# A change to a kernel

A Trainium2 kernel in Tile. Each change is traced through the code before it is run; then its result is given, and at the end why.

## The inputs

The reference program's inputs, by name, type and shape:

~~~text
L0_attn_inputs: float32 [8, 1024, 128]
L0_attn_ln_gamma: float32 [128]
L0_attn_ln_beta: float32 [128]
L0_attn_Wq: float32 [16, 16]
L0_attn_bq: float32 [16]
L0_attn_Wk: float32 [16, 16]
L0_attn_bk: float32 [16]
L0_attn_Wv: float32 [16, 16]
L0_attn_bv: float32 [16]
L0_attn_Wp: float32 [16, 16]
L0_attn_u_bias: float32 [8, 16]
L0_attn_v_bias: float32 [8, 16]
L0_attn_Wo: float32 [128, 128]
L0_attn_bo: float32 [128]
L0_ffn_Wr1: float32 [128, 64]
L0_ffn_br1: float32 [64]
L0_ffn_ln_scale: float32 [64]
L0_ffn_ln_bias: float32 [64]
L0_ffn_Wr2: float32 [64, 8]
L0_ffn_br2: float32 [8]
L0_ffn_W1: float32 [8, 128, 1024]
L0_ffn_b1: float32 [8, 1024]
L0_ffn_W2: float32 [8, 512, 128]
L0_ffn_b2: float32 [8, 128]
~~~

## The kernel

This version passes the check below. Parts that the changes do not touch are left out, as marked.

~~~python
import math
from contextlib import ExitStack
import numpy as np
import concourse.bass as bass
import concourse.bass_types as bass_types
import concourse.tile as tile
from concourse import mybir
from concourse.masks import make_identity
from concourse._compat import with_exitstack
F32 = mybir.dt.float32
BF16 = mybir.dt.bfloat16
I32 = mybir.dt.int32
AF = mybir.ActivationFunctionType
ALU = mybir.AluOpType
AX = mybir.AxisListType
PSUM = bass.MemoryType.PSUM
P = 128
NB, S, D = 8, 1024, 128
H, DH = 8, 16
HG = 4
NG = H // HG
NT = S // P
NTT = NB * NT
QB = 512
NQ = S // QB
TQ = QB // P
NE, FF = 8, 512
NFC = FF // P
DR = 64
BT = 256
HB = BT // P
# ... lines 32 to 43 stand in the diff
def _constants():
    div = np.exp(np.arange(0, D, 2, dtype=np.float32) * np.float32(-math.log(10000.0) / D))
    w = div.astype(np.float64)
    cst = np.zeros((P, C_END))
    tab = np.zeros((NG, P, 3, S))
    tab_u = np.zeros((NG, P, S))
    tab[:, :, 0] = 1.0
    pos = np.arange(S, dtype=np.float64)
    for j in range(HG):
        r = 32 * j
        cst[r + DH:r + 32, C_ONE] = 1.0
        cst[r:r + DH, C_BLK + r:C_BLK + r + 32] = 1.0
    for h in range(H):
# ... lines 57 to 60 left out
        for f in range(DH // 2):
            wf = w[DH // 2 * h + f]
            a, b = DH * h + 2 * f, DH * h + 2 * f + 1
            ra, rb = 32 * j + DH + 2 * f, 32 * j + DH + 2 * f + 1
            base = C_RPAD + 256 * g
            cst[a, base + ra] = cst[b, base + rb] = 1.0
            cst[a, base + P + rb] = cst[b, base + P + ra] = 1.0
            tab[g, [ra, rb], 0] = np.cos(pos * wf)
            tab[g, ra, 1] = np.sin(pos * wf)
            tab[g, rb, 1] = -np.sin(pos * wf)
            tab[g, ra, 2] = np.sin((pos + S - 1) * wf)
            tab[g, rb, 2] = np.cos((pos + S - 1) * wf)
            tab_u[g, ra] = np.sin((pos - 1) * wf)
            tab_u[g, rb] = np.cos((pos - 1) * wf)
# ... lines 75 to 78 left out
    rev = np.tile(NE - np.arange(NE), (P, 1))
    out = {"cst": cst, "tab": tab, "tab_u": tab_u, "lt": np.triu(np.ones((P, P)), 1), "rep": rep, "rev": rev}
    return {k: np.ascontiguousarray(v, dtype=np.float32) for k, v in out.items()}
def _units(qc):
    d0 = qc * TQ
    out = []
    for kt in range(NT):
        if kt >= d0 + TQ:
            out.append(([(1, kt, 0, QB)], [(2, 0, QB - 1, QB)] if kt == d0 + TQ else []))
        elif kt < d0:
            out.append(([(0, kt, 0, QB)], []))
    for i in range(TQ + 1):
        c = i * P
        pieces, cuts = [], []
        if i > 0:
            pieces.append((1, d0 + i - 1, 0, c))
            cuts.append((1, c, max(c - P - 1, 0), c))
        if i < TQ:
            pieces.append((0, d0 + i, c, QB))
            cuts.append((0, c, c, c + P))
        out.append((pieces, cuts))
    return out
@with_exitstack
def kernel_body(ctx: ExitStack, tc: tile.TileContext, a: dict, out: bass.AP):
    nc = tc.nc
    x_v = a["inputs"].rearrange("b (n p) e -> p (b n) e", p=P)
    out_v = out.rearrange("b (n p) e -> p (b n) e", p=P)
    keep = ctx.enter_context(tc.tile_pool(name="keep", bufs=1))
    dram = ctx.enter_context(tc.tile_pool(name="dram", bufs=1, space=bass.MemoryType.DRAM))
# ... lines 108 to 115 stand in the diff
    nc.gpsimd.memset(ones, 1.0)
    wr1_sb = keep.tile([P, DR], F32, name="wr1_sb")
    wr2_sb = keep.tile([DR, NE], F32, name="wr2_sb")
    lns = keep.tile([DR, 2], F32, name="lns")
    lt = keep.tile([P, P], F32, name="lt")
    rev = keep.tile([P, NE], F32, name="rev")
    rows_bc = keep.tile([P, DR + NE], F32, name="rows_bc")
# ... lines 123 to 132 stand in the diff
            nc.vector.tensor_tensor(s, r, r, ALU.mult)
            nc.vector.tensor_tensor(s, s, v, ALU.mult)
            nc.vector.tensor_scalar(s, s, -0.5, 1.5, ALU.mult, ALU.add)
            nc.vector.tensor_tensor(r, r, s, ALU.mult)
    def moments(pool, mv, src, n):
        st = pool.tile([P, 6], F32, name=f"st_{n}", tag="bnst")
        nc.vector.bn_stats(st, src)
# ... lines 140 to 145 stand in the diff
        ps_ms = at.enter_context(tc.tile_pool(name="ps_ms", bufs=1, space=PSUM))
        ps_av = at.enter_context(tc.tile_pool(name="ps_av", bufs=1, space=PSUM))
        def bank(name):
            return ps_ms.tile([P, QB], F32, name=name, tag="ms")
        gb = acst.tile([P, 2], F32, name="gb")
        blk = acst.tile([P, P], F32, name="blk")
        nc.scalar.dma_start(blk, a["cst"][:, C_BLK:C_BLK + P])
        kus = [acst.tile([P, S], F32, name=f"ku{g}") for g in range(NG)]
        identb = acst.tile([P, P], BF16, name="identb")
        make_identity(nc, identb)
        mu = acst.tile([P, P + 1], BF16, name="mu")
        nc.gpsimd.memset(mu, 0.0)
        nc.gpsimd.affine_select(out=mu, in_=mu, compare_op=ALU.is_ge, fill=BIG, base=-2,
                                pattern=[[1, P + 1]], channel_multiplier=-1)
        wide = acst.tile([P, (2 * TQ - 1) * P], F32, name="wide")
        nc.gpsimd.memset(wide, 0.0)
        dg = wide[:, (TQ - 1) * P:TQ * P]
        nc.gpsimd.affine_select(out=dg, in_=dg, compare_op=ALU.is_ge, fill=BIG, base=0,
                                pattern=[[-1, P]], channel_multiplier=1)
# ... lines 165 to 170 stand in the diff
            nc.vector.memset(blkb[32 * j:32 * j + 3, 32 * j:32 * j + 32], 1.0)
        spl = [acst.tile([P, TQ, P], BF16, name=f"spl{k}") for k in range(2)]
        for t in spl:
            nc.vector.memset(t, 0.0)
        wk_p = [acst.tile([P, HG, 32], F32, name=f"wk_p{g}") for g in range(NG)]
        wv_p = [acst.tile([P, HG, 32], F32, name=f"wv_p{g}") for g in range(NG)]
        wo_p = [acst.tile([P, D], F32, name=f"wo_p{g}") for g in range(NG)]
        wc = [acst.tile([P, 2, P], F32, name=f"wc{g}") for g in range(NG)]
        bias = [acst.tile([P, 4], F32, name=f"bias{g}") for g in range(NG)]
        with tc.tile_pool(name="setup", bufs=1) as sp:
            cst = sp.tile([P, C_BLK], F32, name="cst")
            nc.scalar.dma_start(cst, a["cst"][:, 0:C_BLK])
            small = sp.tile([DH, 4, DH], F32, name="small")
            for i, n in enumerate(("Wq", "Wk", "Wv", "Wp")):
                nc.scalar.dma_start(small[:, i, :], a[n])
            sb = sp.tile([DH, 3], F32, name="sb")
            for i, n in enumerate(("bq", "bk", "bv")):
                nc.scalar.dma_start(sb[:, i:i + 1], a[n].rearrange("(p o) -> p o", o=1))
            rep = sp.tile([DH, P], F32, name="rep")
            nc.scalar.dma_start(rep, a["rep"])
            uv = sp.tile([P, 2], F32, name="uv")
# ... lines 192 to 195 left out
            row = sp.tile([1, DR + NE], F32, name="row")
            nc.scalar.dma_start(row[:, 0:DR], a["br1"].rearrange("(o p) -> o p", o=1))
            nc.scalar.dma_start(row[:, DR:], a["br2"].rearrange("(o p) -> o p", o=1))
            for g in range(NG):
                nc.vector.memset(wo_p[g], 0.0)
                for j in range(HG):
                    h = HG * g + j
                    nc.scalar.dma_start(wo_p[g][32 * j:32 * j + DH, :], a["Wo"][DH * h:DH * h + DH, :])
                nc.scalar.dma_start(kus[g], a["tab_u"][g])
            nc.scalar.dma_start(wo_p[0][DH:DH + 1, :], a["bo"].rearrange("(o p) -> o p", o=1))
            nc.gpsimd.dma_start(wr1_sb, a["Wr1"])
            nc.gpsimd.dma_start(wr2_sb, a["Wr2"])
            for i, n in enumerate(("ln_scale", "ln_bias")):
# ... lines 209 to 214 stand in the diff
            rp = sp.tile([P, 67], F32, name="rp")
            nc.vector.tensor_copy(rp, pr[:, 0:67])
            pb = bank("pb")
            nc.tensor.matmul(pb[:, 0:DR + NE], lhsT=ones[0:1, :], rhs=row, start=True, stop=True)
            nc.vector.tensor_copy(rows_bc, pb[:, 0:DR + NE])
            def blocks(dst, i, h0, n):
                nc.vector.tensor_tensor(
                    dst,
                    rp[:, DH * i:DH * i + DH].unsqueeze(1).to_broadcast([P, n, DH]),
                    cst[:, C_BM + h0:C_BM + h0 + n].unsqueeze(2).to_broadcast([P, n, DH]),
                    ALU.mult,
                )
            wq_p = [sp.tile([P, HG, 32], F32, name=f"wq_p{g}") for g in range(NG)]
# ... lines 228 to 231 left out
            wq_b = sp.tile([P, H, DH], F32, name="wq_b")
            blocks(wq_b, 0, 0, H)
            wp_b = sp.tile([P, H, DH], F32, name="wp_b")
            blocks(wp_b, 3, 0, H)
            pt = bank("pt")
            nc.tensor.transpose(pt[:, 0:P], wq_b.rearrange("p h d -> p (h d)"), ident)
            wqT = sp.tile([P, P], F32, name="wqT")
            nc.vector.tensor_copy(wqT, pt[:, 0:P])
            bcol = sp.tile([P, 2], F32, name="bcol")
            nc.vector.tensor_tensor(bcol, uv, rp[:, 64:65].to_broadcast([P, 2]), ALU.add)
            for g in range(NG):
                ppad = cst[:, C_PPAD + P * g:C_PPAD + P * g + P]
                pg = bank(f"pg{g}")
                nc.tensor.matmul(pg[:, 0:2 * P], lhsT=wp_b.rearrange("p h d -> p (h d)"),
                                 rhs=cst[:, C_RPAD + 256 * g:C_RPAD + 256 * g + 256], start=True, stop=True)
                gm = sp.tile([P, 2, P], F32, name=f"gm{g}")
                nc.vector.tensor_copy(gm.rearrange("p k c -> p (k c)"), pg[:, 0:2 * P])
                pm = bank(f"pm{g}")
                nc.tensor.matmul(pm[:, 0:2 * P], lhsT=wqT, rhs=gm.rearrange("p k c -> p (k c)"), start=True, stop=True)
                nc.vector.tensor_copy(wc[g].rearrange("p k c -> p (k c)"), pm[:, 0:2 * P])
                nc.vector.tensor_tensor(wc[g][:, 0, :], wc[g][:, 0, :], wq_p[g].rearrange("p j c -> p (j c)"), ALU.add)
                pc = bank(f"pc{g}")
                for k in range(2):
                    nc.tensor.matmul(pc[:, k:k + 1], lhsT=gm[:, k, :], rhs=bcol[:, 1:2], start=True, stop=(k == 1))
                    if k == 0:
                        nc.tensor.matmul(pc[:, k:k + 1], lhsT=ppad, rhs=bcol[:, 0:1], start=False, stop=True)
# ... lines 258 to 278 stand in the diff
        blocks_ = [(b, g, qc) for b in range(NB) for g in range(NG) for qc in range(NQ)]
        units = [_units(qc) for qc in range(NQ)]
        NU = len(units[0])
        a_units = [("own", TQ - 1)] + [("oth", t) for t in range(TQ)] + [("dia", 0)] + [("own", t) for t in range(TQ - 1)]
        def flat(t):
# ... lines 284 to 289 stand in the diff
            yield "free"
            xts[b] = xt = ap1.tile([P, S], F32, name=f"xT{b}", tag="xT")
            for hf in range(NQ):
                pt = bank(f"xt{b}_{hf}")
                for n in range(TQ):
                    nc.tensor.transpose(pt[:, n * P:(n + 1) * P], xn[:, hf * TQ + n, :], ident)
                nc.scalar.activation(xt[:, hf * QB:(hf + 1) * QB], pt, AF.Identity, bias=gb[:, 1:2], scale=gb[:, 0:1])
                yield
        def keys(b, g, s):
            u, xt, ku, bs = f"{b}_{g}", xts[b], kus[g], bias[g]
            tbs = []
            for hf in range(NQ):
                tb = ap2.tile([P, 3, QB], F32, name=f"tb{u}_{hf}", tag="tb")
                nc.sync.dma_start(tb, a["tab"][g][:, :, hf * QB:hf * QB + QB])
                tbs.append(tb)
            z = ap2.tile([P, S + 1], F32, name=f"z{u}", tag="z")
            zu = ap2.tile([P, S], F32, name=f"zu{u}", tag="zu")
            kl = ap2.tile([P, S + 1], F32, name=f"kl{u}", tag="kl")
            s.update(zs=(z, zu), ks=(kl, ku))
            for t in (z, kl):
                nc.vector.memset(t[:, S:S + 1], 0.0)
            yield "free"
            for hf in range(NQ):
                c, tb = slice(hf * QB, hf * QB + QB), tbs[hf]
                ts = []
                for k in range(2):
                    pq = bank(f"pq{u}_{hf}_{k}")
                    nc.tensor.matmul(pq, lhsT=wc[g][:, k, :], rhs=xt[:, c], start=True, stop=True)
                    t = ap1.tile([P, QB], F32, name=f"t{k}{u}_{hf}", tag=f"t{k}")
                    nc.vector.scalar_tensor_tensor(t, pq, bs[:, k:k + 1], tb[:, k, :], ALU.add, ALU.mult)
                    ts.append(t)
                    if k == 0:
                        yield
                nc.gpsimd.tensor_tensor(z[:, c], ts[0], ts[1], ALU.add)
                yield
                pk = bank(f"pk{u}_{hf}")
                nc.tensor.matmul(pk, lhsT=flat(wk_p[g]), rhs=xt[:, c], start=True, stop=True)
                nc.scalar.activation(kl[:, c], pk, AF.Identity, bias=bs[:, 2:3])
                nc.gpsimd.tensor_tensor(kl[:, c], kl[:, c], tb[:, 2, :], ALU.add)
                if hf == 0:
                    yield
            for j in range(HG):
                r, e = 32 * j, 32 * j + DH
                nc.sync.dma_start(ku[r:e, :], kl[r:e, 0:S])
                nc.sync.dma_start(zu[r:e, :], z[r:e, 0:S])
                nc.sync.dma_start(zu[e:r + 32, :], z[e:r + 32, 1:S + 1])
            yield
        def values(b, g, s):
# ... lines 338 to 347 left out
            for hf in range(NQ):
                pt = bank(f"vt{u}_{hf}")
# ... lines 350 to 354 left out
        def band(n):
            b, g, qc = blocks_[n]
# ... lines 357 to 367 left out
            pt = bank(f"pbt{n}").rearrange("p (t c) -> p t c", c=P)
# ... lines 369 to 376 left out
        def pieces_a(n, k):
            qc = blocks_[n][2]
# ... lines 379 to 386 left out
        def pieces_b(n, k):
            qc = blocks_[n][2]
            return [(up, kt * P, qc * QB + c0, c1 - c0, c0) for up, kt, c0, c1 in units[qc][k][0]]
        def products(work):
            lists = []
            for j, ps, (n, k), byq, begun, more in work:
                b, g, qc = blocks_[n]
# ... lines 394 to 399 left out
            for i in range(max(len(l) for l in lists)):
                for l in lists:
                    if i < len(l):
                        j, ps, lhs, rhs, l0, r0, w, c0, first, final = l[i]
# ... lines 404 to 435 left out
        def cut(n, k):
            px = pxs[n, k]
            for up, c, lo, hi in units[blocks_[n][2]][k][1]:
# ... lines 439 to 441 left out
                elif up:
                    nc.gpsimd.affine_select(out=w, in_=w, compare_op=ALU.is_ge, fill=0.0, base=c - P - 2 - lo,
                                            pattern=[[0, HG], [-1, hi - lo]], channel_multiplier=1)
                else:
                    nc.gpsimd.affine_select(out=w, in_=w, compare_op=ALU.is_ge, fill=0.0, base=0,
                                            pattern=[[0, HG], [1, hi - lo]], channel_multiplier=-1)
        def shifts(n):
# ... lines 449 to 458 left out
            pt = ps_ms.tile([P, QB], BF16, name=f"mt{n}", tag="ms")
# ... lines 460 to 463 left out
            yield
        def weigh(n, k):
            b, g, qc = blocks_[n]
            va, px = state[b, g]["va"], pxs.pop((n, k))
            if k == 0:
                avs[n] = ps_av.tile([P, QB], F32, name=f"av{n}", tag="av")
            for up, kt, c0, c1 in units[qc][k][0]:
# ... lines 471 to 473 left out
        def beside(n):
            b, g, qc = blocks_[n]
            q0 = qc * QB
            pm = bank(f"pm{n}")
            nc.tensor.matmul(pm, lhsT=blkb, rhs=mts[n], start=True, stop=True)
            eb = ap2.tile([P, QB], F32, name=f"eb{n}", tag="eb")
            nc.vector.tensor_tensor(eb, pm, bands.pop(n)[0], ALU.add)
            nc.scalar.activation(eb, eb, AF.Exp)
            nc.gpsimd.tensor_tensor(eb, eb, state[b, g]["vt"][:, q0 + 1:q0 + 1 + QB], ALU.mult)
            ebs[n] = eb
            yield
        def close(n):
            b, g, qc = blocks_[n]
            cx = ap1.tile([P, QB], F32, name=f"cx{n}", tag="cx")
            nc.vector.tensor_tensor(cx, avs.pop(n), ebs.pop(n), ALU.add)
            yield
            pn = bank(f"pn{n}").rearrange("p (t c) -> p t c", c=P)
            for t in range(TQ):
                nc.tensor.transpose(pn[:, t, :], cx[:, t * P:(t + 1) * P], ident)
            rd = ap1.tile([P, TQ, HG], F32, name=f"rd{n}", tag="rd")
            nc.vector.reciprocal(rd, pn.rearrange("p t (j x) -> p t j x", x=32)[:, :, :, DH])
            rx = ap1.tile([P, TQ * HG, 32], F32, name=f"rx{n}", tag="rx")
            nc.gpsimd.tensor_copy(rx, flat(rd).unsqueeze(2).to_broadcast([P, TQ * HG, 32]))
            yield
            pr_ = bank(f"pr{n}")
            for t in range(TQ):
                nc.tensor.transpose(pr_[:, t * P:(t + 1) * P], flat(rx[:, t * HG:(t + 1) * HG, :]), ident)
            nc.vector.tensor_tensor(cx, cx, pr_, ALU.mult)
            yield
            po = bank(f"po{n}").rearrange("p (n e) -> p n e", e=D)
            for t in range(TQ):
                nc.tensor.matmul(po[:, t, :], lhsT=cx[:, t * P:(t + 1) * P], rhs=wo_p[g], start=True, stop=True)
            t0 = b * NT + qc * TQ
            nc.vector.tensor_tensor(xall[:, t0:t0 + TQ, :], po, xall[:, t0:t0 + TQ, :], ALU.add)
            yield
# ... lines 509 to 521 stand in the diff
        for m, (b, g) in enumerate(groups):
            state[b, g] = {}
            t0 = 2 * NU * m
            if m > 0:
                if g == 0:
                    add(t0 - 2 * NU + 3, t0 - 9, 2, prepare, b)
                add(t0 - NU + 2, t0 - 2, 1, keys, b, g, state[b, g])
                add(t0 - NU + 7, t0 + 6, 1, values, b, g, state[b, g])
        for n in range(len(blocks_)):
            t0 = NU * n
            add(t0 + 2, t0 + 6, 3, band, n)
            add(t0 + LAG_B + 2, t0 + LAG_B + 8, 1, beside, n)
        def run(gen):
            for _ in gen:
                pass
        with tc.manual_schedule():
            run(prepare(0))
# ... lines 539 to 546 stand in the diff
                ready = [e for e in live if e[1] <= h]
                if full and len(ready) < 2 and not any(e[0] <= h // 2 for e in ready):
                    return
                ready.sort(key=lambda e: e[0])
                for e in ready:
                    e[1] = h + e[2]
                    did = next(e[3], "end")
                    if did == "end":
                        live.remove(e)
                    if did is None:
                        break
            def now(t, lag):
                return divmod(t - lag, NU) if lag <= t < total + lag else None
            free, soon = [0, 1], [2, 3, 4, 5]
            begun = {}
            for t in range(last):
                ua, ub = now(t, 0), now(t, LAG_B)
                if ua and ua[1] == 0:
                    mx[ua[0]] = [ap2.tile([P, TQ, HG], F32, name=f"{m}{ua[0]}", tag=m) for m in ("own", "oth")]
                    mx[ua[0]].append(ap2.tile([P, HG, TQ], F32, name=f"dia{ua[0]}", tag="dia"))
                for half in range(2):
                    ja, jb = ((0, 1), (2, 3)) if half == 0 else ((2, 3), (0, 1))
                    kb = free
# ... lines 570 to 572 left out
                    if ub:
                        pb_ = [begun.pop(k) if k in begun else scores(k) for k in kb]
# ... lines 575 to 594 left out
                    free, soon = rest, kb + ka
                    if half == 0:
                        w = now(t, LAG_W)
                        if w:
                            weigh(*w)
                            if w[1] == NU - 1:
                                cl = close(w[0])
                                next(cl)
                                live.append([t + 8, 2 * t + 2, 2, cl])
                    elif ua and ua[1] == NU - 1:
                        sh = shifts(ua[0])
# ... lines 606 to 721 stand in the diff
            return t
        KB = REG // BT
        steps = tab([[0, NE], [BT, KB]], "steps")
        eid = tab([[REG, NE]], "eid")
# ... lines 726 to 731 stand in the diff
        nc.vector.tensor_tensor(tk, cnt.unsqueeze(2).to_broadcast([P, NE, KB]), steps, ALU.is_gt)
        nblk = rk.tile([P, NE], F32, name="nblk")
        nc.vector.tensor_reduce(nblk, tk, AX.X, ALU.add)
        ends = rk.tile([P, NE], F32, name="ends")
        nc.vector.tensor_copy(ends[:, 0:1], nblk[:, 0:1])
        for e in range(1, NE):
            nc.vector.tensor_tensor(ends[:, e:e + 1], ends[:, e - 1:e], nblk[:, e:e + 1], ALU.add)
        done = rk.tile([P, NBLK, NE], F32, name="done")
        tmp = rk.tile([P, NBLK, NE], F32, name="tmp")
        eb_ = rk.tile([P, NBLK], F32, name="eb_")
        kb = rk.tile([P, NBLK], F32, name="kb")
        cb = rk.tile([P, NBLK], F32, name="cb")
        def wide_(t):
            return t.unsqueeze(1).to_broadcast([P, NBLK, NE])
        nc.vector.tensor_tensor(done, wide_(ends), bi, ALU.is_le)
        nc.vector.tensor_reduce(eb_, done, AX.X, ALU.add)
        nc.vector.tensor_tensor(done, done, wide_(nblk), ALU.mult)
        nc.vector.tensor_reduce(kb, done, AX.X, ALU.add)
        nc.vector.tensor_tensor(kb, bi[:, :, 0], kb, ALU.subtract)
        nc.vector.tensor_tensor(tmp, eb_.unsqueeze(2).to_broadcast([P, NBLK, NE]), ee, ALU.is_equal)
        nc.vector.tensor_tensor(tmp, tmp, wide_(cnt), ALU.mult)
        nc.vector.tensor_reduce(cb, tmp, AX.X, ALU.add)
        nc.vector.tensor_scalar(kb, kb, float(BT), None, ALU.mult)
        rel = rk.tile([P, NBLK, HB], F32, name="rel")
        ok = rk.tile([P, NBLK, HB], F32, name="ok")
        def halves(t):
            return t.unsqueeze(2).to_broadcast([P, NBLK, HB])
        nc.vector.tensor_tensor(rel, inrow, halves(kb), ALU.add)
        nc.vector.tensor_tensor(ok, rel, halves(cb), ALU.is_lt)
        unused = tab([[BT, NBLK], [1, HB]], "unused", NPAIR, HB)
        nc.vector.scalar_tensor_tensor(unused, ok, 0.0, unused, ALU.is_equal, ALU.mult)
        nc.vector.tensor_copy(yoff, unused)
        nc.vector.scalar_tensor_tensor(kb, eb_, float(REG), kb, ALU.mult, ALU.add)
        nc.vector.tensor_scalar(brow[:, 1, :], kb, float(NE * REG), None, ALU.min)
        nc.vector.tensor_scalar(brow[:, 0, :], eb_, float(NE - 1), float(P), ALU.min, ALU.mult)
    wp = ctx.enter_context(tc.tile_pool(name="wp", bufs=WBUFS))
    xp = ctx.enter_context(tc.tile_pool(name="xp", bufs=XBUFS))
    f2 = ctx.enter_context(tc.tile_pool(name="f2", bufs=2))
    f3 = ctx.enter_context(tc.tile_pool(name="f3", bufs=3))
    ps_h = ctx.enter_context(tc.tile_pool(name="ps_h", bufs=4, space=PSUM))
# ... lines 772 to 778 stand in the diff
                order.enter_context(tc.issue_after(issued[-2].ins))
            row = nc.sync.value_load(brow[0:1, k, i:i + 1], min_val=0, max_val=most)
        rows = src[bass.ds(row, n), :]
        if n > P:
            rows = rows.rearrange("(p r) x -> p (r x)", p=P)
        issued.append(nc.sync.dma_start(to, rows))
    def fetch_rows(i):
        xb = xp.tile([P, HB, XW], F32, name=f"xb{i}", tag="xb")
        fetch(xb.rearrange("p r x -> p (r x)"), xs, 1, i, NE * REG, BT)
        return xb
    def fetch_weights(i):
# ... lines 790 to 792 left out
    def turn_in(i, xb):
        pt = ps_x.tile([P, BT], F32, name=f"xp{i}", tag="x")
        for k in range(HB):
            nc.tensor.transpose(pt[:, k * P:(k + 1) * P], xb[:, k, 0:D], ident)
        xt = f2.tile([P, BT], F32, name=f"xt{i}", tag="xt")
        nc.vector.tensor_copy(xt, pt)
        return xt
    W2_0, B1_0 = 2 * FF, 2 * FF + NFC * D
    B2_0 = B1_0 + 2 * NFC
    def hidden(i, wb, xt):
        gt = f2.tile([P, NFC, BT], F32, name=f"gt{i}", tag="gt")
        for c in range(NFC):
            ph = ps_h.tile([P, 2, BT], F32, name=f"h{i}_{c}", tag="h")
            nc.tensor.matmul(ph[:, 1, :], lhsT=wb[:, FF + c * P:FF + (c + 1) * P], rhs=xt, start=True, stop=True)
            nc.tensor.matmul(ph[:, 0, :], lhsT=wb[:, c * P:(c + 1) * P], rhs=xt, start=True, stop=True)
            gl = f3.tile([P, BT], F32, name=f"gl{i}_{c}", tag="gl")
            nc.scalar.activation(gl, ph[:, 1, :], AF.Gelu_apprx_tanh, bias=wb[:, B1_0 + NFC + c:B1_0 + NFC + c + 1])
            nc.vector.scalar_tensor_tensor(gt[:, c, :], ph[:, 0, :], wb[:, B1_0 + c:B1_0 + c + 1], gl, ALU.add, ALU.mult)
        return gt
    def result(i, wb, xb, gt):
        y = ps_y.tile([P, BT], F32, name=f"y{i}", tag="y")
        for c in range(NFC):
            nc.tensor.matmul(y, lhsT=wb[:, W2_0 + c * D:W2_0 + (c + 1) * D], rhs=gt[:, c, :], start=(c == 0), stop=(c == NFC - 1))
        yb = f2.tile([P, BT], F32, name=f"yb{i}", tag="yb")
        nc.scalar.activation(yb, y, AF.Identity, bias=wb[:, B2_0:B2_0 + 1])
        return i, xb, yb
    def send(i, xb, yb):
        pt = ps_t.tile([P, HB, D], F32, name=f"yp{i}", tag="t")
        for k in range(HB):
            nc.tensor.transpose(pt[:, k, :], yb[:, k * P:(k + 1) * P], ident)
        yo = f3.tile([P, HB, D], F32, name=f"yo{i}", tag="yo")
# ... lines 824 to 848 left out
    for b in range(NB):
        sl = slice(b * NT, (b + 1) * NT)
        yk = []
        for k in range(2):
            t = fin.tile([P, NT, D], F32, name=f"yk{b}_{k}", tag=f"yk{k}")
            r0 = k * NB * S + b * S
# ... lines 855 to 867 left out
    return np.concatenate(parts, axis=2).reshape(NE * P, WW)
# ... lines 869 to 886 left out
~~~

## The check

Each version is built for the chip and then run in the instruction-level simulator with its race detector on. The run must end, and the outputs must be finite and agree with the reference within bounds. A version can fail by a data race, a semaphore race, a deadlock, NaN or inf, wrong values, a read of memory that it has not written, or a refusal by the build. The simulator fills memory that was never written with NaN and refuses most reads of bytes that still belong to an earlier tile. Tile gives a tile its slot at its first write; tiles of one tag take their slots in the order in which the code first writes them, while other ready work may be reordered; a deadlock over slots is found when the kernel is built.

## Change 1, to the kernel above

~~~diff
--- before.py
+++ after.py
@@ -32,12 +32,12 @@
 WBUFS, XBUFS = 4, 7
 NPAIR = 2 * NB * S
 NBLK = NPAIR // BT + NE - 1
-REG = NB * S
+REG = NB * S + BT
 XW = D + 2
 WW = 2 * FF + NFC * D + 2 * NFC + 1
 SCALE = 1.0 / math.sqrt(D)
 BIG = -1.0e30
-PBUFS = 4
+PBUFS = 3
 C_PPAD, C_RPAD = 0, 256
 C_BM, C_ONE, C_BLK = 768, 776, 777
 C_END = 905
@@ -108,8 +108,7 @@
     xs = dram.tile([NE * REG + BT, XW], F32, name="xs")
     ys = dram.tile([NPAIR + NBLK * BT, D], F32, name="ys")
     xall = keep.tile([P, NTT, D], F32, name="xall")
-    for b in range(NB):
-        nc.sync.dma_start(xall[:, b * NT:(b + 1) * NT, :], x_v[:, b * NT:(b + 1) * NT, :])
+    nc.sync.dma_start(xall[:, 0:NT, :], x_v[:, 0:NT, :])
     ident = keep.tile([P, P], F32, name="ident")
     make_identity(nc, ident)
     ones = keep.tile([P, P], F32, name="ones")
@@ -123,10 +122,14 @@
     mv1 = keep.tile([P, NTT, 2], F32, name="mv1")
     mv2 = keep.tile([P, NTT, 2], F32, name="mv2")
     r1 = keep.tile([P, NTT], F32, name="r1")
-    def rsqrt(pool, r, var, eps, tag):
-        v = pool.tile([P, NTT], F32, name=f"rv_{tag}", tag="rs_v")
+    offs = keep.tile([P, NE], F32, name="offs")
+    dsts = keep.tile([P, NTT, 2], I32, name="dsts")
+    zero = keep.tile([P, HB * XW], F32, name="zero")
+    def rsqrt(pool, r, var, eps):
+        n = var.shape[1]
+        v = pool.tile([P, n], F32, name="rs_v", tag=f"rs_v{n}")
+        s = pool.tile([P, n], F32, name="rs_s", tag=f"rs_s{n}")
         nc.vector.tensor_scalar(v, var, float(eps), None, ALU.add)
-        s = pool.tile([P, NTT], F32, name=f"rs_{tag}", tag="rs_s")
         nc.vector.tensor_scalar(s.bitcast(I32), v.bitcast(I32), 1, None, ALU.logical_shift_right)
         nc.vector.tensor_scalar(r.bitcast(I32), s.bitcast(I32), -1.0, 1597463007.0, ALU.mult, ALU.add)
         for _ in range(4):
@@ -140,6 +143,10 @@
         nc.vector.bn_aggr(mv[:, n, :], st)
     def col(mv, k):
         return mv[:, :, k:k + 1].rearrange("p n o -> p (n o)")
+    xs_v = bass_types.dram_disjoint_views(xs, 2 * NTT)
+    nc.vector.memset(zero, 0.0)
+    nc.gpsimd.iota(dsts, pattern=[[P, NTT], [NB * S, 2]], base=0, channel_multiplier=1)
+    nc.gpsimd.iota(offs, pattern=[[REG, NE]], base=0, channel_multiplier=0, allow_small_or_imprecise_dtypes=True)
     with ExitStack() as at:
         acst = at.enter_context(tc.tile_pool(name="acst", bufs=1))
         sct = [at.enter_context(tc.tile_pool(name=f"ps_s{k}", bufs=1, space=PSUM)) for k in range(6)]
@@ -165,6 +172,7 @@
         nc.vector.tensor_copy(wide[:, TQ * P:TQ * P + 1], mu[:, P:P + 1])
         onesb = acst.tile([P, P], BF16, name="onesb")
         nc.vector.memset(onesb, 1.0)
+        ltb = acst.tile([P, P], BF16, name="ltb")
         blkb = acst.tile([P, P], BF16, name="blkb")
         nc.vector.memset(blkb, 0.0)
         for j in range(HG):
@@ -209,6 +217,12 @@
                 nc.gpsimd.dma_start(lns[:, i:i + 1], a[n].rearrange("(p o) -> p o", o=1))
             nc.gpsimd.dma_start(lt, a["lt"])
             nc.gpsimd.dma_start(rev, a["rev"])
+            nc.gpsimd.dma_start(xs[NE * REG:NE * REG + BT, :].rearrange("(p r) x -> p (r x)", p=P), zero)
+            nc.gpsimd.dma_start(ys[NPAIR:NPAIR + P, :], zero[:, 0:D])
+            nc.vector.tensor_scalar(wr2_sb, wr2_sb, 0.5, None, ALU.mult)
+            nc.vector.tensor_copy(ltb, lt)
+            for b in range(1, NB):
+                nc.scalar.dma_start(xall[:, b * NT:(b + 1) * NT, :], x_v[:, b * NT:(b + 1) * NT, :])
             pr = bank("pr")
             nc.tensor.matmul(pr[:, 0:64], lhsT=rep, rhs=small.rearrange("p w d -> p (w d)"), start=True, stop=True)
             nc.tensor.matmul(pr[:, 64:67], lhsT=rep, rhs=sb, start=True, stop=True)
@@ -258,21 +272,6 @@
                 nc.tensor.matmul(pc[:, 2:4], lhsT=ppad, rhs=rp[:, 65:67], start=True, stop=True)
                 nc.vector.tensor_copy(bias[g], pc[:, 0:4])
                 nc.vector.tensor_tensor(bias[g][:, 3:4], bias[g][:, 3:4], cst[:, C_ONE:C_ONE + 1], ALU.add)
-            for n in range(NTT):
-                moments(sp, mv1, xall[:, n, :], n)
-            var2 = sp.tile([P, NTT], F32, name="var2")
-            r1b = sp.tile([P, NTT], F32, name="r1b")
-            rsqrt(sp, r1, col(mv1, 1), 1e-5, "a")
-            nc.vector.tensor_tensor(var2, r1, r1, ALU.mult)
-            nc.vector.tensor_tensor(var2, var2, col(mv1, 1), ALU.mult)
-            rsqrt(sp, r1b, var2, 1e-5, "b")
-            nc.vector.tensor_tensor(r1, r1, r1b, ALU.mult)
-        zero = acst.tile([P, 4 * XW], F32, name="zero")
-        nc.vector.memset(zero, 0.0)
-        nc.gpsimd.dma_start(ys[NPAIR:NPAIR + P, :], zero[:, 0:D])
-        nc.gpsimd.dma_start(xs[NE * REG:, :].rearrange("(p r) x -> p (r x)", p=P), zero[:, 0:HB * XW])
-        for r0 in range(0, NE * REG, 4 * P):
-            nc.gpsimd.dma_start(xs[r0:r0 + 4 * P, :].rearrange("(p r) x -> p (r x)", p=P), zero)
         ap1 = at.enter_context(tc.tile_pool(name="ap1", bufs=1))
         ap2 = at.enter_context(tc.tile_pool(name="ap2", bufs=2))
         app = at.enter_context(tc.tile_pool(name="app", bufs=PBUFS))
@@ -284,6 +283,18 @@
             return t.rearrange("p j c -> p (j c)")
         def prepare(b):
             sl = slice(b * NT, (b + 1) * NT)
+            for n in range(b * NT, (b + 1) * NT):
+                moments(rk, mv1, xall[:, n, :], n)
+                if n % 2:
+                    yield "free"
+            var, var2 = col(mv1, 1)[:, sl], rk.tile([P, NT], F32, name=f"var2{b}", tag="var2")
+            rb = rk.tile([P, NT], F32, name=f"rb{b}", tag="rb")
+            rsqrt(rk, r1[:, sl], var, 1e-5)
+            nc.vector.tensor_tensor(var2, r1[:, sl], r1[:, sl], ALU.mult)
+            nc.vector.tensor_tensor(var2, var2, var, ALU.mult)
+            yield "free"
+            rsqrt(rk, rb, var2, 1e-5)
+            nc.vector.tensor_tensor(r1[:, sl], r1[:, sl], rb, ALU.mult)
             xn = ap1.tile([P, NT, D], F32, name=f"xn{b}", tag="xn")
             nc.gpsimd.tensor_tensor(xn, xall[:, sl, :], col(mv1, 0)[:, sl].unsqueeze(2).to_broadcast([P, NT, D]), ALU.subtract)
             nc.gpsimd.tensor_tensor(xn, xn, r1[:, sl].unsqueeze(2).to_broadcast([P, NT, D]), ALU.mult)
@@ -509,13 +520,116 @@
             if g == NG - 1:
                 for t in range(t0, t0 + TQ):
                     moments(ap2, mv2, xall[:, t, :], t)
+                routes.append(route(b, qc))
             yield "free"
+        def route(b, qc):
+            u, t0 = f"{b}_{qc}", b * NT + qc * TQ
+            sl = slice(t0, t0 + TQ)
+            def small(name, shape, dt=F32):
+                return rk.tile([P] + shape, dt, name=f"{name}{u}", tag=name)
+            rw = ap2.tile([P, TQ, 2, XW], F32, name=f"rw{u}", tag="rw")
+            xn = rw[:, :, 0, 0:D]
+            r2 = small("r2", [TQ])
+            rsqrt(rk, r2, col(mv2, 1)[:, sl], 1e-5)
+            nc.gpsimd.tensor_tensor(xn, xall[:, sl, :], col(mv2, 0)[:, sl].unsqueeze(2).to_broadcast([P, TQ, D]), ALU.subtract)
+            nc.gpsimd.tensor_tensor(xn, xn, r2.unsqueeze(2).to_broadcast([P, TQ, D]), ALU.mult)
+            nc.vector.tensor_copy(rw[:, :, :, D + 1:XW].bitcast(I32), dsts[:, sl, :].unsqueeze(3))
+            yield "free"
+            nc.scalar.copy(rw[:, :, 1, 0:D], xn)
+            pt = bank(f"yt{u}")
+            for n in range(TQ):
+                nc.tensor.transpose(pt[:, n * P:(n + 1) * P], rw[:, n, 0, 0:D], ident)
+            xlT = ap1.tile([P, QB], F32, name=f"xlT{u}", tag="xlT")
+            nc.scalar.copy(xlT, pt)
+            yield
+            ph = bank(f"ph{u}")[:, 0:TQ * DR].rearrange("p (n k) -> p n k", k=DR)
+            for n in range(TQ):
+                nc.tensor.matmul(ph[:, n, :], lhsT=xlT[:, n * P:(n + 1) * P], rhs=wr1_sb, start=True, stop=True)
+            hs = small("hs", [TQ, DR])
+            mvh = small("mvh", [TQ, 2])
+            nc.vector.tensor_tensor(hs, ph, rows_bc[:, 0:DR].unsqueeze(1).to_broadcast([P, TQ, DR]), ALU.add)
+            yield
+            for n in range(TQ):
+                moments(rk, mvh, hs[:, n, :], n)
+            rh = small("rh", [TQ])
+            rsqrt(rk, rh, col(mvh, 1), 1e-6)
+            nc.gpsimd.tensor_tensor(hs, hs, col(mvh, 0).unsqueeze(2).to_broadcast([P, TQ, DR]), ALU.subtract)
+            nc.gpsimd.tensor_tensor(hs, hs, rh.unsqueeze(2).to_broadcast([P, TQ, DR]), ALU.mult)
+            yield "free"
+            pt = bank(f"ht{u}")
+            for n in range(TQ):
+                nc.tensor.transpose(pt[0:DR, n * P:(n + 1) * P], hs[:, n, :], ident)
+            hT = ap1.tile([DR, QB], F32, name=f"hT{u}", tag="hT")
+            nc.scalar.activation(hT, pt[0:DR, :], AF.Identity, bias=lns[:, 1:2], scale=lns[:, 0:1])
+            th = ap1.tile([DR, QB], F32, name=f"th{u}", tag="th")
+            nc.gpsimd.tensor_tensor(th, hT, hT, ALU.mult)
+            nc.gpsimd.tensor_scalar(th, th, 0.044715, 1.0, ALU.mult, ALU.add)
+            nc.gpsimd.tensor_tensor(th, th, hT, ALU.mult)
+            nc.scalar.activation(th, th, AF.Tanh, scale=0.7978845608028654)
+            yield
+            nc.vector.scalar_tensor_tensor(hT, th, 1.0, hT, ALU.add, ALU.mult)
+            yield "free"
+            pl = bank(f"pl{u}")[:, 0:TQ * NE].rearrange("p (n k) -> p n k", k=NE)
+            for n in range(TQ):
+                nc.tensor.matmul(pl[:, n, :], lhsT=hT[:, n * P:(n + 1) * P], rhs=wr2_sb, start=True, stop=True)
+            lg = small("lg", [TQ, NE])
+            nc.vector.tensor_tensor(lg, pl, rows_bc[:, DR:].unsqueeze(1).to_broadcast([P, TQ, NE]), ALU.add)
+            yield
+            def over(t):
+                return t.unsqueeze(2).to_broadcast([P, TQ, NE])
+            ex, tt = small("ex", [TQ, NE]), small("tt", [TQ, NE])
+            ss = [small(f"s{k}", [TQ, NE]) for k in range(2)]
+            top = small("top", [TQ])
+            ms = [small(f"m{k}", [TQ]) for k in range(2)]
+            nc.vector.tensor_reduce(top, lg, AX.X, ALU.max)
+            nc.vector.tensor_tensor(lg, lg, over(top), ALU.subtract)
+            nc.scalar.activation(ex, lg, AF.Exp)
+            yield "free"
+            def first(sel, src, m):
+                nc.vector.tensor_reduce(m, src, AX.X, ALU.max)
+                nc.vector.tensor_tensor(tt, src, over(m), ALU.is_equal)
+                nc.vector.tensor_tensor(tt, tt, rev.unsqueeze(1).to_broadcast([P, TQ, NE]), ALU.mult)
+                nc.vector.tensor_reduce(top, tt, AX.X, ALU.max)
+                nc.vector.tensor_tensor(sel, tt, over(top), ALU.is_equal)
+            first(ss[0], ex, ms[0])
+            nc.vector.scalar_tensor_tensor(lg, ss[0], -4.0, ex, ALU.mult, ALU.add)
+            first(ss[1], lg, ms[1])
+            sel = small("sel", [TQ + 1, NE], BF16)
+            nc.vector.tensor_tensor(sel[:, 0:TQ, :], ss[0], ss[1], ALU.add)
+            nc.vector.memset(sel[:, TQ:TQ + 1, :], 0.0)
+            nc.vector.tensor_tensor(top, ms[0], ms[1], ALU.add)
+            nc.vector.reciprocal(top, top)
+            for k in range(2):
+                nc.vector.tensor_tensor(rw[:, :, k, D:D + 1], ms[k].unsqueeze(2), top.unsqueeze(2), ALU.mult)
+            yield "free"
+            pr = bank(f"rank{u}")[:, 0:(TQ + 1) * NE].rearrange("p (n k) -> p n k", k=NE)
+            nc.tensor.matmul(pr[:, 0:TQ, :], lhsT=ltb, rhs=sel[:, 0:TQ, :], start=True, stop=False)
+            nc.tensor.matmul(pr[:, TQ, :], lhsT=ltb, rhs=sel[:, TQ, :], start=False, stop=False)
+            for n in range(TQ):
+                nc.tensor.matmul(pr[:, n + 1:TQ + 1, :], lhsT=onesb,
+                                 rhs=sel[:, n:n + 1, :].to_broadcast([P, TQ - n, NE]), start=False, stop=(n == TQ - 1))
+            pos, at_ = small("pos", [TQ + 1, NE]), small("at", [TQ, NE])
+            nc.vector.tensor_tensor(pos, pr, offs.unsqueeze(1).to_broadcast([P, TQ + 1, NE]), ALU.add)
+            nc.vector.tensor_copy(offs, pos[:, TQ, :])
+            slot = ap2.tile([P, TQ, 2], I32, name=f"slot{u}", tag="slot")
+            for k in range(2):
+                nc.vector.tensor_tensor(at_, pos[:, 0:TQ, :], ss[k], ALU.mult)
+                nc.vector.tensor_reduce(top, at_, AX.X, ALU.add)
+                nc.vector.tensor_copy(slot[:, :, k], top)
+            yield
+            for n in range(TQ):
+                for k in range(2):
+                    nc.gpsimd.indirect_dma_start(
+                        xs_v[2 * (t0 + n) + k], bass.IndirectOffsetOnAxis(ap=slot[:, n, k:k + 1], axis=0),
+                        rw[:, n, k, :], None)
+                    yield "free"
         xts, state, bands, mx, mts, pxs, avs, ebs = {}, {}, {}, {}, {}, {}, {}, {}
         groups = [(b, g) for b in range(NB) for g in range(NG)]
         ap3 = at.enter_context(tc.tile_pool(name="ap3", bufs=3))
+        rk = at.enter_context(tc.tile_pool(name="rk", bufs=1))
         LAG_B, LAG_W = NU + 1, NU + 3
         total = len(blocks_) * NU
-        last = total + LAG_W + 12
+        last = total + LAG_W
         side = []
         def add(slot, due, gap, make, *args):
             side.append((2 * slot, due, gap, make, args))
@@ -539,8 +653,10 @@
             run(keys(0, 0, state[0, 0]))
             run(values(0, 0, state[0, 0]))
             side.sort(key=lambda e: e[0])
-            live = []
+            live, routes = [], []
             def aside(h, full):
+                if routes and not any(e[0] > last for e in live):
+                    live.append([last + 1, h + 1, 1, routes.pop(0)])
                 while side and side[0][0] <= h:
                     _, due, gap, make, args = side.pop(0)
                     live.append([due, h, gap, make(*args)])
@@ -606,116 +722,17 @@
                         next(sh)
                         live.append([0, 2 * t + 2, 1, sh])
                     aside(2 * t + half, half == 0)
-            assert not live and not side
+            h = 2 * last
+            while live or side or routes:
+                aside(h, False)
+                h += 1
+    issued = []
     fp = ctx.enter_context(tc.tile_pool(name="fp", bufs=1))
-    xs_v = bass_types.dram_disjoint_views(xs, 2 * NTT)
     ys_v = bass_types.dram_disjoint_views(ys, NBLK * HB)
     brow = fp.tile([P, 2, NBLK], I32, name="brow")
     yoff = fp.tile([P, NBLK, HB], I32, name="yoff")
     with ExitStack() as ro:
-        rk = ro.enter_context(tc.tile_pool(name="rk", bufs=1))
-        r2p = ro.enter_context(tc.tile_pool(name="r2p", bufs=2))
-        ps_w = ro.enter_context(tc.tile_pool(name="ps_w", bufs=2, space=PSUM))
-        ps_n = ro.enter_context(tc.tile_pool(name="ps_n", bufs=2, space=PSUM))
-        rows = rk.tile([P, NTT, 2, XW], F32, name="rows")
-        dsts = rk.tile([P, NTT, 2], I32, name="dsts")
-        nc.gpsimd.iota(dsts, pattern=[[P, NTT], [NB * S, 2]], base=0, channel_multiplier=1)
-        nc.vector.tensor_copy(rows[:, :, :, D + 1:XW].bitcast(I32), dsts.unsqueeze(3))
-        ltb = rk.tile([P, P], BF16, name="ltb")
-        nc.vector.tensor_copy(ltb, lt)
-        onesb = rk.tile([P, P], BF16, name="onesb")
-        nc.gpsimd.memset(onesb, 1.0)
-        offs = rk.tile([P, NE], F32, name="offs")
-        nc.gpsimd.iota(offs, pattern=[[REG, NE]], base=0, channel_multiplier=0, allow_small_or_imprecise_dtypes=True)
-        r2 = rk.tile([P, NTT], F32, name="r2")
-        rsqrt(rk, r2, col(mv2, 1), 1e-5, "c")
-        hs = rk.tile([P, NTT, DR], F32, name="hs")
-        mvh = rk.tile([P, NTT, 2], F32, name="mvh")
-        for b in range(NB):
-            sl = slice(b * NT, (b + 1) * NT)
-            xn = rows[:, sl, 0, 0:D]
-            nc.gpsimd.tensor_tensor(xn, xall[:, sl, :], col(mv2, 0)[:, sl].unsqueeze(2).to_broadcast([P, NT, D]), ALU.subtract)
-            nc.gpsimd.tensor_tensor(xn, xn, r2[:, sl].unsqueeze(2).to_broadcast([P, NT, D]), ALU.mult)
-            nc.vector.tensor_copy(rows[:, sl, 1, 0:D], xn)
-            pt = ps_w.tile([P, S], F32, name=f"yt{b}", tag="w")
-            for n in range(NT):
-                nc.tensor.transpose(pt[:, n * P:(n + 1) * P], rows[:, b * NT + n, 0, 0:D], ident)
-            xlT = r2p.tile([P, S], F32, name=f"xlT{b}", tag="xlT")
-            nc.scalar.copy(xlT, pt)
-            ph = ps_n.tile([P, NT, DR], F32, name=f"ph{b}", tag="n")
-            for n in range(NT):
-                nc.tensor.matmul(ph[:, n, :], lhsT=xlT[:, n * P:(n + 1) * P], rhs=wr1_sb, start=True, stop=True)
-            nc.vector.tensor_tensor(hs[:, sl, :], ph, rows_bc[:, 0:DR].unsqueeze(1).to_broadcast([P, NT, DR]), ALU.add)
-            for n in range(b * NT, (b + 1) * NT):
-                moments(r2p, mvh, hs[:, n, :], n)
-        rh = rk.tile([P, NTT], F32, name="rh")
-        rsqrt(rk, rh, col(mvh, 1), 1e-6, "d")
-        lg = rk.tile([P, NTT, NE], F32, name="lg")
-        for b in range(NB):
-            sl = slice(b * NT, (b + 1) * NT)
-            hb = hs[:, sl, :]
-            nc.gpsimd.tensor_tensor(hb, hb, col(mvh, 0)[:, sl].unsqueeze(2).to_broadcast([P, NT, DR]), ALU.subtract)
-            nc.gpsimd.tensor_tensor(hb, hb, rh[:, sl].unsqueeze(2).to_broadcast([P, NT, DR]), ALU.mult)
-            pt = ps_w.tile([P, S], F32, name=f"ht{b}", tag="w")
-            for n in range(NT):
-                nc.tensor.transpose(pt[0:DR, n * P:(n + 1) * P], hs[:, b * NT + n, :], ident)
-            hT = r2p.tile([DR, S], F32, name=f"hT{b}", tag="hT")
-            nc.scalar.activation(hT, pt[0:DR, :], AF.Gelu_apprx_tanh, bias=lns[:, 1:2], scale=lns[:, 0:1])
-            pl = ps_n.tile([P, NT, NE], F32, name=f"pl{b}", tag="n")
-            for n in range(NT):
-                nc.tensor.matmul(pl[:, n, :], lhsT=hT[:, n * P:(n + 1) * P], rhs=wr2_sb, start=True, stop=True)
-            nc.vector.tensor_tensor(lg[:, sl, :], pl, rows_bc[:, DR:].unsqueeze(1).to_broadcast([P, NT, NE]), ALU.add)
-        def over(t):
-            return t.unsqueeze(2).to_broadcast([P, NTT, NE])
-        revb = rev.unsqueeze(1).to_broadcast([P, NTT, NE])
-        ex = rk.tile([P, NTT, NE], F32, name="ex")
-        tt = rk.tile([P, NTT, NE], F32, name="tt")
-        ss = [rk.tile([P, NTT, NE], F32, name=f"s{k}") for k in range(2)]
-        top = rk.tile([P, NTT], F32, name="top")
-        ms = [rk.tile([P, NTT], F32, name=f"m{k}") for k in range(2)]
-        nc.vector.tensor_reduce(top, lg, AX.X, ALU.max)
-        nc.vector.tensor_tensor(lg, lg, over(top), ALU.subtract)
-        nc.scalar.activation(ex, lg, AF.Exp)
-        def first(sel, src, m):
-            nc.vector.tensor_reduce(m, src, AX.X, ALU.max)
-            nc.vector.tensor_tensor(tt, src, over(m), ALU.is_equal)
-            nc.vector.tensor_tensor(tt, tt, revb, ALU.mult)
-            nc.vector.tensor_reduce(top, tt, AX.X, ALU.max)
-            nc.vector.tensor_tensor(sel, tt, over(top), ALU.is_equal)
-        first(ss[0], ex, ms[0])
-        nc.vector.scalar_tensor_tensor(lg, ss[0], -4.0, ex, ALU.mult, ALU.add)
-        first(ss[1], lg, ms[1])
-        sel = rk.tile([P, NTT + 1, NE], BF16, name="sel")
-        nc.vector.tensor_tensor(sel[:, 0:NTT, :], ss[0], ss[1], ALU.add)
-        nc.vector.memset(sel[:, NTT:NTT + 1, :], 0.0)
-        nc.vector.tensor_tensor(top, ms[0], ms[1], ALU.add)
-        nc.vector.reciprocal(top, top)
-        for k in range(2):
-            nc.vector.tensor_tensor(rows[:, :, k, D:D + 1], ms[k].unsqueeze(2), top.unsqueeze(2), ALU.mult)
-        slot = rk.tile([P, NTT, 2], I32, name="slot")
-        for b in range(NB):
-            b0 = b * NT
-            pr = ps_n.tile([P, NT + 1, NE], F32, name=f"rank{b}", tag="n")
-            nc.tensor.matmul(pr[:, 0:NT, :], lhsT=ltb, rhs=sel[:, b0:b0 + NT, :], start=True, stop=False)
-            nc.tensor.matmul(pr[:, NT, :], lhsT=ltb, rhs=sel[:, NTT, :], start=False, stop=False)
-            for n in range(NT):
-                nc.tensor.matmul(pr[:, n + 1:NT + 1, :], lhsT=onesb,
-                                 rhs=sel[:, b0 + n:b0 + n + 1, :].to_broadcast([P, NT - n, NE]),
-                                 start=False, stop=(n == NT - 1))
-            pos = r2p.tile([P, NT + 1, NE], F32, name=f"pos{b}", tag="pos")
-            nc.vector.tensor_tensor(pos, pr, offs.unsqueeze(1).to_broadcast([P, NT + 1, NE]), ALU.add)
-            nc.vector.tensor_copy(offs, pos[:, NT, :])
-            for k in range(2):
-                at_ = r2p.tile([P, NT, NE], F32, name=f"at{b}_{k}", tag="at")
-                nc.vector.tensor_tensor(at_, pos[:, 0:NT, :], ss[k][:, b0:b0 + NT, :], ALU.mult)
-                af = r2p.tile([P, NT], F32, name=f"af{b}_{k}", tag="af")
-                nc.vector.tensor_reduce(af, at_, AX.X, ALU.add)
-                nc.vector.tensor_copy(slot[:, b0:b0 + NT, k], af)
-            for n in range(b0, b0 + NT):
-                for k in range(2):
-                    nc.gpsimd.indirect_dma_start(
-                        xs_v[2 * n + k], bass.IndirectOffsetOnAxis(ap=slot[:, n, k:k + 1], axis=0),
-                        rows[:, n, k, :], None)
+        rk = ro.enter_context(tc.tile_pool(name="rk2", bufs=1))
         def tab(pattern, name, base=0, chan=0):
             t = rk.tile([P] + [c for _, c in pattern], F32, name=name)
             nc.gpsimd.iota(t, pattern=pattern, base=base, channel_multiplier=chan, allow_small_or_imprecise_dtypes=True)
@@ -726,6 +743,14 @@
         inrow = tab([[0, NBLK], [1, HB]], "inrow", 0, HB)
         bi = tab([[1, NBLK], [0, NE]], "bi")
         ee = tab([[0, NBLK], [1, NE]], "ee")
+        tail = rk.tile([P, NE], I32, name="tail")
+        nc.vector.tensor_copy(tail, offs)
+        for e in range(NE):
+            with ExitStack() as order:
+                if len(issued) > 1:
+                    order.enter_context(tc.issue_after(issued[-2].ins))
+                row = nc.sync.value_load(tail[0:1, e:e + 1], min_val=0, max_val=NE * REG - BT)
+            issued.append(nc.sync.dma_start(xs[bass.ds(row, BT), :].rearrange("(p r) x -> p (r x)", p=P), zero))
         cnt = rk.tile([P, NE], F32, name="cnt")
         nc.vector.tensor_tensor(cnt, offs, eid, ALU.subtract)
         tk = rk.tile([P, NE, KB], F32, name="tk")
@@ -772,7 +797,6 @@
     ps_x = ctx.enter_context(tc.tile_pool(name="ps_x", bufs=1, space=PSUM))
     ps_y = ctx.enter_context(tc.tile_pool(name="ps_y", bufs=2, space=PSUM))
     ps_t = ctx.enter_context(tc.tile_pool(name="ps_t", bufs=1, space=PSUM))
-    issued = []
     def fetch(to, src, k, i, most, n):
         with ExitStack() as order:
             if len(issued) > 1:
~~~

### Trace

1. Hunks in order:
- Constants: `REG = NB * S + BT` = 8448 (was 8192), `PBUFS` 4 to 3.
- `xall`: only batch 0 is loaded at the top. The others move to `nc.scalar` DMAs in setup.
- New `keep` tiles `offs`, `dsts`, `zero`. `rsqrt` now sizes itself from `var.shape[1]`, with tags `rs_v{n}`/`rs_s{n}`.
- `xs_v`, the memset and two iotas come early. `ltb` goes to `acst`.
- Setup zeroes only the spare `xs` block and a `ys` block, and halves `wr2_sb`. The moments and the full `xs` clearing are removed.
- `prepare` computes its own moments and `r1`. `close` appends a `route`. `route` is new, with pool `rk` (bufs=1).
- `last` is shortened, `aside` starts routes, and a final drain loop is added.
- The old routing block is removed. A `tail` loop writes zeros at runtime rows of `xs`. `issued` moves up.

2. Do all rows of `xs` that are read have a writer? Expert e starts at e·8448 and `offs[e]` ends at e·8448 + cnt. Blocks cover ceil(cnt/256)·256 rows, at most cnt + 255. The tail DMA writes `xs[bass.ds(row, BT), :]`, that is rows cnt..cnt+255. With cnt = 1: block rows 0..255, scatter row 0, tail 1..256. With cnt = 256: one block, no tail needed. With cnt = 8192: 32 blocks, and the tail ends at 8448, exactly the region's end. Unused blocks read from `NE * REG` = 67584, zeroed in setup by `xs[NE * REG:NE * REG + BT, :]`. `zero` is [128, 260] and 256·130/128 = 260, so the shapes match. Every row has a writer.

3. Bounds of `value_load`: `max_val=NE * REG - BT` = 67328, and the largest value is 7·8448 + 8192 = 67328. The integers are below 2^24, so the fp32 to I32 copy is exact. `KB` = 33 exactly, and cnt ≤ 8192 is covered by the steps 0..8192.

4. Is a tail write ordered with the scatters through `xs_v`? The tail position derives from the final `offs`, which says nothing about DMA completion. The rows, however, are disjoint: scattered rows lie below cnt and the tail at or above it. The later `fetch` reads `xs` through the base tile after writes through views, a pattern already used. Creating the views before the spare-block write matters only if a scatter touched rows from 67584 up; none does. How the view helper records accesses is not printed, but between the scatters and the tail or spare-block writes no byte overlap depends on it here. The tail DMAs write different regions of one tile at runtime offsets and are followed by reads of that tile, which Tile tracks.

5. PSUM in `route`: `bank` has one slot (tag `ms`), so does any yield leave a live bank behind? `yt`: four transposes, `nc.scalar.copy(xlT, pt)`, then yield. `ph`: matmuls, add into `hs`, then yield. `ht`: read by the activation in the same segment. `pl`: read into `lg` before yield. `rank`: read into `pos` before yield. None is held across a yield, so interleaving with `keys`, `close` or `band` cannot form a slot cycle here.

6. Accumulation in `rank`. The first matmul, `start=True`, writes columns 0..31 and clears the bits of the whole bank (the Trainium skill's PSUM page). `pr[:, TQ, :]` with `start=False` finds clear bits and overwrites with 0. Then n=0 adds to entries 1..4, n=1 to 2..4 and n=3 to entry 4, `stop` there. Entry 4 is the block total, and `tensor_copy(offs, pos[:, TQ, :])` carries it. Operands are bf16 against bf16, and 0/1 counts accumulate in fp32.

7. Can two routes overlap and disturb `offs` or the one-slot `rk` tiles? `if routes and not any(e[0] > last for e in live)` admits one, because a route's own due is `last + 1` = 301. NU = 9 and total = 288, so last = 300. `close(31)` is created at t = 299 with due 307, above `last`; it holds routes back only until it ends. Popping is FIFO, so order follows (b, qc).

8. Does everything drain? `weigh` of the last unit runs at t − 12 = 287, t = 299 = last − 1, inside the loop. Then `while live or side or routes` runs `aside(h, False)` with rising h; every live item becomes ready and, with `full` false, never returns early. The route appended by the last `close` is in `routes` before that generator ends. It terminates.

9. `prepare` is longer: is `xts[b]` set before `keys` reads it? Relative to t0, `prepare` starts at half −30 and `keys` at −14. Four moment yields, one after the variance, one after `xn`; segment 7 sets `xts[b]`. With gap 2 from −29 that is −17. Its due, t0 − 9, sorts before `keys` (t0 − 2). Earlier dues can delay it: `band` (gap 3) and `values` by a few halves, `shifts` around −18. The slack is about three halves, and at −14 a ready `prepare` still goes first. The yields of `band` and `values` are partly left out, so this is not fully countable; the printed numbers leave it meeting the date.

10. Moments of batch b must precede the change of `xall` by `close` of batch b. `prepare(b)` runs before its first block; `close` writes slices of its own batch only. Batches 1..7 are written by scalar DMAs in setup under the same tile, so the reads wait.

11. `PBUFS` = 3: px of unit u is made at slot u + 10, and `weigh` runs at u + 12 in half 0. While u is written, u−1 and u−2 are held; u−3 was weighed one slot earlier. Three suffice if the pool carries only px with one tile per unit. The allocation lines are left out, but `pxs.pop((n, k))` agrees with one per unit.

12. Values: GELU tanh is 0.5·x·(1 + tanh(0.79788·(x + 0.044715x³))). `th` = (0.044715·h² + 1)·h, then Tanh with the scale, then `(th + 1)·hT`; the 0.5 sits in `wr2_sb`, scaled after its DMA. The bias `br2` is added unscaled, correctly. `rw` columns: 0..127 in both halves (k=1 by `nc.scalar.copy`), D by the weights, D+1 by `dsts`. All 130 are written before the scatter.

13. Engines: the new `nc.gpsimd` operands `xn`, `hs`, `th`, `hT` are all SBUF; PSUM is read by vector and scalar. View indices reach 2·63 + 1 = 127 of 128. `rw` and `slot` have two slots, and their reuse waits for the DMAs that read them. `rk` is rebound only after all generators end.

14. Space: `ap1` gains 6144 bytes, `ap2` about 8.4 KB, `rk` a few KB, against one px buffer and the old `zero`. The total cannot be formed from the printed lines.

15. Weighing: no certain fault was found. Residual risks are the space during attention, the `prepare` date and view tracking. The riskiest new access is the read of unscattered rows of `xs`, closed by `issued.append(nc.sync.dma_start(xs[bass.ds(row, BT), :]...` together with the extra BT in `REG`. The forecast is that the version passes.

Verdict before the run: it passes the check (chance of passing: 77 in 100).

### Result

The version passed the check.

## Why change 1 passed

A near version deadlocked:

~~~text
DeadlockException: Deadlock detected!
Tile rw1_0_4808 (needed by I-4831, InstTensorTensor from kernel.py::535) is waiting for a slot of tag 'rw' of pool 'ap2' (bufs=2); all of that tag's slots are held by rw0_0_2599, rw0_1_3230.
Tile sc4_4871 (needed by I-4873, InstMatmult from kernel.py::416) is waiting for a slot of tag 'sc4' (without tag= or offset=, a tile's tag is its name) of pool 'ps_s4' (bufs=1); all of that tag's slots are held by sc4_4836.
If the tiles on a line above must be live at the same time, raise bufs= for their tag or give some of them another tag.
  line 904, in kernel: with tile.TileContext(nc) as tc:
~~~

From that version to this one:

~~~diff
--- before.py
+++ after.py
@@ -521,6 +521,5 @@
                 for t in range(t0, t0 + TQ):
                     moments(ap2, mv2, xall[:, t, :], t)
-                now_ = now_at[0]
-                live.append([now_ // 2 + 40, now_ + 1, 2, route(b, qc)])
+                routes.append(route(b, qc))
             yield "free"
         def route(b, qc):
@@ -631,5 +630,5 @@
         LAG_B, LAG_W = NU + 1, NU + 3
         total = len(blocks_) * NU
-        last = total + LAG_W + 30
+        last = total + LAG_W
         side = []
         def add(slot, due, gap, make, *args):
@@ -655,7 +654,8 @@
             run(values(0, 0, state[0, 0]))
             side.sort(key=lambda e: e[0])
-            live, now_at = [], [0]
+            live, routes = [], []
             def aside(h, full):
-                now_at[0] = h
+                if routes and not any(e[0] > last for e in live):
+                    live.append([last + 1, h + 1, 1, routes.pop(0)])
                 while side and side[0][0] <= h:
                     _, due, gap, make, args = side.pop(0)
@@ -723,5 +723,8 @@
                         live.append([0, 2 * t + 2, 1, sh])
                     aside(2 * t + half, half == 0)
-            assert not live and not side
+            h = 2 * last
+            while live or side or routes:
+                aside(h, False)
+                h += 1
     issued = []
     fp = ctx.enter_context(tc.tile_pool(name="fp", bufs=1))
~~~

The easiest place to break is the two-slot tag `rw` in `ap2`. A route writes `rw` in its first segment and still reads it in the eight scatters at its end, after ten earlier yields. If a third route starts while two are unfinished, its first write needs a slot whose last readers stand later in the traced order.

The near version appended `route(b, qc)` straight to `live` from each `g == NG - 1` close. Its message shows exactly this: `rw1_0_4808`, needed by I-4831, waits while `rw0_0_2599` and `rw0_1_3230` hold both slots. I-4831 is likely the subtraction into `xn`. The `sc4_4871` wait is likely a consequence, with engines held in order behind it.

Here `close` only queues. A route enters `live` under `if routes and not any(e[0] > last for e in live)` and carries due `last + 1`, so an unfinished route bars the next. The earlier route has therefore issued all its scatters before the next writes `rw`. The `while live or side or routes` loop finishes what attention leaves over. The deciding rule is the slot count, from the code and the message: a slot is released only after the tile's last access.

The trace in hindsight. Step 7 decided it. It found the gate, the due of 301 against `last` = 300, and FIFO order, though it asked about `offs` and the `rk` tiles and did not name the `rw` slot cycle that the same line prevents. Step 8 supplies the drain.

Step 9 (the `prepare` date) and step 11 (one px tile per unit) rested partly on left-out lines. Step 14 could not form the space total, and step 4 left view tracking open. The pass settles for this build that the tiles fit, that three px buffers raise no deadlock and that `xts[b]` exists in time. It also shows no race on `xs` in the simulator; it settles nothing about a chip.

To carry over. When long generators are interleaved with other work under a manual schedule, count how many instances can be live between a tile's first write and its last read, and compare that with the tag's `bufs`. Look for the line that bars one instance too many, and for the loop that drains the queue behind it.
